# A change to a kernel

A Trainium2 kernel in raw Bass for eight cores. Each change is traced through the code before it is run; then its result is given, and at the end why.

## The inputs

From the reference program:

~~~python
kernel_name = 'mk_seq_preln_d1_jaxref_1024_a17713'
def setup_inputs(seed: int = 0):
    np.random.seed(seed)
    _w = jnp.asarray
    def _L0_attn_setup():
        import jax, jax.numpy as jnp
        import numpy as np
        import math
        N_HEADS = 16
        def _rope_tables(seq_len, head_dim):
            pos = jnp.arange(seq_len, dtype=jnp.float32)
            freqs = jnp.exp(jnp.arange(0, head_dim, 2, dtype=jnp.float32) * (-math.log(10000.0) / head_dim))
            angles = pos[:, None] * freqs[None, :]
            cos_emb = jnp.zeros((seq_len, head_dim), jnp.float32).at[:, 0::2].set(jnp.cos(angles))
            sin_emb = jnp.zeros((seq_len, head_dim), jnp.float32).at[:, 1::2].set(jnp.sin(angles))
            return (cos_emb, sin_emb)
        key = jax.random.key(seed)
        ks = jax.random.split(key, 5)
        B, S, D = (2, 2048, 1024)
        scale = 1.0 / math.sqrt(D)
        return {'x': jax.random.normal(ks[0], (B, S, D), jnp.float32), 'Wq': jax.random.normal(ks[1], (D, D), jnp.float32) * scale, 'Wk': jax.random.normal(ks[2], (D, D), jnp.float32) * scale, 'Wv': jax.random.normal(ks[3], (D, D), jnp.float32) * scale, 'Wo': jax.random.normal(ks[4], (D, D), jnp.float32) * scale}
    _L0_attn_in = _L0_attn_setup()
    def _L0_ffn_setup():
        import jax, jax.numpy as jnp
        import numpy as np
        EPS = 1e-05
        def rmsnorm(x):
            return x * jax.lax.rsqrt(jnp.mean(x * x, axis=-1, keepdims=True) + EPS)
        def act_quant(x):
            scale = 127.0 / jnp.clip(jnp.max(jnp.abs(x), axis=-1, keepdims=True), 1e-05)
            q = jnp.clip(jnp.round(x * scale), -128.0, 127.0) / scale
            return x + jax.lax.stop_gradient(q - x)
        def weight_quant(w):
            scale = 1.0 / jnp.clip(jnp.mean(jnp.abs(w)), 1e-05)
            q = jnp.clip(jnp.round(w * scale), -1.0, 1.0) / scale
            return w + jax.lax.stop_gradient(q - w)
        def bitlinear(x, w, b):
            xq = act_quant(rmsnorm(x))
            wq = weight_quant(w)
            return jnp.einsum('bsd,fd->bsf', xq, wq) + b
        key = jax.random.key(seed)
        k0, k1, k2 = jax.random.split(key, 3)
        B, S, D, F = (2, 8192, 1024, 4096)
        x = jax.random.normal(k0, (B, S, D), dtype=jnp.float32)
        w1 = jax.random.normal(k1, (F, D), dtype=jnp.float32) * (1.0 / np.sqrt(D))
        b1 = jnp.zeros((F,), dtype=jnp.float32)
        w2 = jax.random.normal(k2, (D, F), dtype=jnp.float32) * (1.0 / np.sqrt(F))
        b2 = jnp.zeros((D,), dtype=jnp.float32)
        return {'x': x, 'w1': w1, 'b1': b1, 'w2': w2, 'b2': b2}
    _L0_ffn_in = _L0_ffn_setup()
    _d = {
        "L0_attn_x": _L0_attn_in["x"],
        "L0_attn_Wq": _L0_attn_in["Wq"],
        "L0_attn_Wk": _L0_attn_in["Wk"],
        "L0_attn_Wv": _L0_attn_in["Wv"],
        "L0_attn_Wo": _L0_attn_in["Wo"],
        "L0_ffn_w1": _L0_ffn_in["w1"],
        "L0_ffn_b1": _L0_ffn_in["b1"],
        "L0_ffn_w2": _L0_ffn_in["w2"],
        "L0_ffn_b2": _L0_ffn_in["b2"],
    }
    _x0 = _d["L0_attn_x"]
    _d["L0_attn_x"] = jax.random.normal(jax.random.fold_in(jax.random.key(seed), 1), (4, 4096, 1024), dtype=_x0.dtype)
    del _x0
    return _d
~~~

## The kernel

This version passes the check below. Parts that the changes do not touch are left out, as marked.

~~~python
import math
from contextlib import ExitStack
import numpy as np
import concourse.bass as bass
import concourse.mybir as mybir
from concourse.bass_utils import run_bass_kernel_spmd
F32 = mybir.dt.float32
BF16 = mybir.dt.bfloat16
F16 = mybir.dt.float16
F8 = mybir.dt.float8e4
AF = mybir.ActivationFunctionType
ALU = mybir.AluOpType
AX = mybir.AxisListType.X
B, S, D, FF = 4, 4096, 1024, 4096
TQ = S // 2
NDC = D // 128
NP = 8
NTB = S // 512
NQB = TQ // 512
NKT = S // 128
NBLK = NQB * NP
NIT = NBLK * NKT
NTT = TQ // 128
EPS = 1e-5
RND = 1536.0
SCALE = 0.125
NE = 6
NKC = 9
# ... lines 29 to 39 stand in the diff
        self.slot = {}
# ... lines 41 to 51 stand in the diff
        self.slot[(kind, t, i)] = len(self.slot)
        if self.step < NSTEP:
            for _ in range(n):
                if self.free > 0:
                    self.free -= 1
                    self.burst[self.step] += 1
                    continue
                while self.credit <= 0:
                    self.step += 1
                    self.credit += self.share(self.step)
                if self.step >= NSTEP:
                    return
                self.ops[self.step] += 1
                self.credit -= cost
            self.slot_step[(kind, t, i)] = self.step
# ... lines 67 to 104 stand in the diff
        for t in range(t0 + 1, NTT):
            self.wo(t)
        for t in range(t0, NTT):
            self.rows_in(t, 0, 4)
            if t > t0:
                self.turn(t - 1)
# ... lines 111 to 117 stand in the diff
    nc = bass.Bass("TRN2", target_bir_lowering=False)
    def din(name, shape):
        return nc.dram_tensor(name, shape, F32, kind="ExternalInput").ap()
    x_tm = din("x_tm", [S, D])
    wqE = din("wqE", [D, 512])
    wkE = din("wkE", [D, 512])
    wvT = din("wvT", [D, D])
    woT = din("woT", [D, D])
    w1T = din("w1T", [D, FF])
    w2T = din("w2T", [FF, D])
    b1r = din("b1r", [1, FF])
    b2r = din("b2r", [1, D])
    cosT = din("cosT", [128, S])
    sinT = din("sinT", [128, S])
    eyef = din("eyef", [128, 128])
    hblk = din("hblk", [128, 128])
    y_out = nc.dram_tensor("y", [TQ, D], F32, kind="ExternalOutput").ap()
    kscr = nc.dram_tensor("kscr", [16, 32, 2, S], BF16).ap()
    qscr = nc.dram_tensor("qscr", [16, 32, 2, TQ], BF16).ap()
    vscr = nc.dram_tensor("vscr", [NP, 128, NKT, 128], BF16).ap()
    woscr = nc.dram_tensor("woscr", [D, D], BF16).ap()
    st_all = ExitStack()
    with st_all:
        def mk(stack, name, shape, dtype=F32):
            return stack.enter_context(nc.sbuf_tensor(name, shape, dtype))
        SEMS = [
            "sBAR", "dEYF", "dEYB", "dEYE", "dWk", "dWq", "dWv0", "dWv1", "dCS0",
            "dCS1", "dCS2", "dWOS",
            "dXa0", "dXa1", "dXa2", "dXa3", "dXa4", "dXa5", "dXa6", "dXa7",
            "dA0", "dA1", "dA2", "dA3", "aW1", "vST", "aR", "vZ", "gZ", "pZT", "aZT", "pKQ", "vKR",
            "aKS", "pN", "vN", "pV", "aVE", "dKS0", "dKS1", "dKS2", "dKS3", "dKS4",
# ... lines 149 to 155 stand in the diff
        ]
        SM = {n: st_all.enter_context(nc.semaphore(n)) for n in SEMS}
        eye_f = mk(st_all, "eye_f", [128, 128])
        eye_b = mk(st_all, "eye_b", [128, 128], BF16)
        eye_h = mk(st_all, "eye_h", [128, 128], F16)
        ones_f = mk(st_all, "ones_f", [128, 128])
        ones_b = mk(st_all, "ones_b", [128, 32], BF16)
        negG = mk(st_all, "negG", [128, NP])
        epsv = mk(st_all, "epsv", [128, 1])
        eps2v = mk(st_all, "eps2v", [128, 1])
        tinyv = mk(st_all, "tinyv", [128, 1])
        nrnd = mk(st_all, "nrnd", [128, 1])
        a1m = mk(st_all, "a1m", [128, 1])
        a2m = mk(st_all, "a2m", [128, 1])
        thr1 = mk(st_all, "thr1", [128, 1])
        nthr1 = mk(st_all, "nthr1", [128, 1])
        thr2 = mk(st_all, "thr2", [128, 1])
        nthr2 = mk(st_all, "nthr2", [128, 1])
        a1q = mk(st_all, "a1q", [128, 1])
        a2q = mk(st_all, "a2q", [128, 1])
        PS = st_all.enter_context(nc.psum_tensor("PS", [128, 4096], F32))
        block = st_all.enter_context(nc.Block())
        bar_k = [0]
        def barrier_all():
            k = bar_k[0] + 1
            def mkbar(e):
                e.drain().then_inc(SM["sBAR"], 1)
                e.wait_ge(SM["sBAR"], 5 * k)
# ... lines 184 to 189 left out
        Vp = [mk(st_all, "Vp0", [128, NKT, 128], BF16)]
        h = mk(st_all, "h", [128, FF])
        wst = [h[:, i * 1024:(i + 1) * 1024] for i in range(4)]
        WSEM = [SM[f"dWs{i}"] for i in range(4)]
# ... lines 194 to 225 left out
        KQ = []
        for kind in ("k", "q"):
            for i in range(4):
                KQ.append((0, kind, i))
# ... lines 230 to 250 left out
        def _(e):
            def load_rot(lo, hi, sem):
                e.dma_start(out=cos_s[:, lo:hi], in_=cosT[:, lo:hi]
                            ).then_inc(sem, 16)
                e.dma_start(out=sin_s[:, lo:hi], in_=sinT[:, lo:hi]
                            ).then_inc(sem, 16)
            def store_kq(n):
                tb, kind, i = KQ[n]
                scr = kscr if kind == "k" else qscr
# ... lines 260 to 265 left out
            def store_v(tb, lo, hi, sem):
                e.dma_start(out=vscr[lo:hi, :, 4 * tb:4 * tb + 4, :].rearrange(
                                "m p j d -> p m (j d)"),
                            in_=vst[tb % NVS][:, lo:hi, :, :].rearrange(
# ... lines 270 to 301 left out
            e.dma_start(out=Vp[0][:, NKT - 4:NKT, :],
                        in_=vscr[0, :, NKT - 4:NKT, :]
# ... lines 304 to 308 left out
        def _(e):
            def load_w(src, dst, sem):
                for hf in range(2):
                    e.dma_start(
                        out=dst[:, 4 * hf:4 * hf + 4, :],
                        in_=src[hf * 512:(hf + 1) * 512, :].rearrange(
# ... lines 315 to 326 left out
            for t in range(4, NKT):
# ... lines 328 to 335 left out
            for g in range(4):
                e.dma_start(out=wst[g], in_=w2T[g * 128:(g + 1) * 128, :]
                            ).then_inc(WSEM[g], 16)
# ... lines 339 to 343 left out
            e.dma_start(out=Vp[0][:, 0:NKT - 4, :],
                        in_=vscr[0, :, 0:NKT - 4, :]).then_inc(SM["dP1"], 16)
        @block.vector
        def _(e):
# ... lines 348 to 354 left out
            def stats(t):
                if t >= NKT:
# ... lines 357 to 366 left out
            def rot(n):
                tb, kind, i = KQ[n]
# ... lines 369 to 383 left out
            def normmax(n):
                tb, kind, i = KQ[n]
                dst = knm if kind == "k" else qnm
                e.wait_ge(SM["pN"], n + 1)
                e.reduce_max(dst[:, i, tb:tb + 1], bank(4 + n % 2), axis=AX
# ... lines 389 to 408 left out
            for n in range(8, NKQ):
                tb, kind, i = KQ[n]
                normmax(n - 3)
                rot(n)
                if kind == "k":
# ... lines 414 to 417 left out
            e.reduce_max(kqm[:, 0:4], knm[:], axis=AX)
            e.reduce_max(kqm[:, 4:8], qnm[:], axis=AX)
            e.wait_ge(SM["aW1"], 32)
            e.reduce_sum(w1s1[:], w1sum[:], axis=AX)
            e.drain().then_inc(SM["vG"], 1)
            e.wait_ge(SM["pG"], 1)
            e.reduce_max(g44[:], PS[0:4, 0:256].rearrange(
                "p (a b) -> p a b", b=64), axis=AX)
# ... lines 426 to 441 left out
        def _(e):
            e.wait_ge(SM["vG"], 1)
            def rstd(t):
                if t >= NKT:
# ... lines 446 to 452 left out
            def evac_z(t):
                if t >= NKT:
# ... lines 455 to 478 left out
            def load_x(t):
                if t >= NKT:
# ... lines 481 to 488 left out
            def load_w1(ch):
# ... lines 490 to 493 left out
                e.dma_start(
                    out=wst[ch % 4],
# ... lines 496 to 498 left out
            def w1abs(ch):
                e.wait_ge(ASEM[ch % 4], 16 * (ch // 4 + 1))
                e.activation(wst[ch % 4], wst[ch % 4], AF.Abs,
# ... lines 502 to 522 left out
            for tb in range(1, NTB - 1):
                for i in range(4):
# ... lines 525 to 537 left out
                    for _ in range(2 if (4 * (tb - 1) + i) % 3 == 2 else 1):
# ... lines 539 to 551 left out
        def _(e):
            e.wait_ge(SM["dEYB"], 16)
            def tr_z(t):
                if t >= NKT:
# ... lines 556 to 570 left out
            def proj_kq(n):
                tb, kind, i = KQ[n]
                w = wk_b if kind == "k" else wq_b
                if n in (0, 4):
                    e.wait_ge(SM["dWk" if kind == "k" else "dWq"], 32)
# ... lines 576 to 662 left out
        Vp.append(mk(st_all, "Vp1", [128, NKT, 128], BF16))
        Et = [mk(st_all, f"Et{i}", [128, 1024], BF16) for i in range(NE)]
        q1s = mk(st_all, "q1s", [128, D], F16)
        q1f = mk(st_all, "q1f", [128, NDC, 128], BF16)
        q2s = [mk(st_all, f"q2s{i}", [128, 1024], F16) for i in range(2)]
        q2f = mk(st_all, "q2f", [128, 32, 128], BF16)
        y1 = [mk(st_all, f"y1_{i}", [128, D]) for i in range(NY)]
        ctx = mk(st_all, "ctx", [128, NP, 512], BF16)
        b1b = mk(st_all, "b1b", [128, FF])
        b2b = mk(st_all, "b2b", [128, D])
        Dn = mk(st_all, "Dn", [128, 512])
        Cn = mk(st_all, "Cn", [128, 512])
        Tn = mk(st_all, "Tn", [128, 512])
        wgt = mk(st_all, "wgt", [128, 1024], BF16)
        w2sum = mk(st_all, "w2sum", [128, 32])
        w2s1 = mk(st_all, "w2s1", [128, 1])
        bs2 = mk(st_all, "bs2", [128, 2, 6])
        lnmv = mk(st_all, "lnmv", [128, 4, 2])
        mxn = mk(st_all, "mxn", [128, 4, 2])
        r2 = mk(st_all, "r2", [128, 4])
        s1c = mk(st_all, "s1c", [128, 4])
        k1c = mk(st_all, "k1c", [128, 4])
        c1o = mk(st_all, "c1o", [128, 4])
        tA = mk(st_all, "tA", [128, 4])
        tB = mk(st_all, "tB", [128, 4])
        ss4 = mk(st_all, "ss4", [128, 4])
        hm = mk(st_all, "hm", [128, 2])
        s2a = mk(st_all, "s2a", [128, 1])
        mx1 = mk(st_all, "mx1", [128, 1])
        rr = mk(st_all, "rr", [128, 1])
        am2 = mk(st_all, "am2", [128, 1])
# ... lines 694 to 699 stand in the diff
        def cV(b):
            return bank(6 if b < NP and b % 2 else 4)
        def cD(b):
            return bank(7 if b < NP and b % 2 else 5)
        SLOT = PLAN.slot
        K0 = SLOT[("wo", NTT - 4, 0)]
        TAIL_BANKS = [6 + K0 % 2, 6 + (K0 + 1) % 2, 0, 1, 2, 3, 4, 5]
        TAIL = range(NTT - 4, NTT)
        DONE = {}
        n_act = 0
        for (kind, t, i), k in SLOT.items():
            if kind == "t2" and t in TAIL:
                n_act += 1
                DONE[k] = (SM["aX"], n_act)
            else:
                DONE[k] = (SM["vX"], k + 1 - n_act)
        hk = [Kp[i].ap().bitcast(F32) for i in range(2)]
        qe = [Et[i].ap().bitcast(F16) for i in (4, 5)]
        def spare(t):
            return t in TAIL and t % 2 == 1
        def hs(t, lo, n):
            if spare(t):
                return hk[lo // 2048][:, lo % 2048:lo % 2048 + n]
            return h[:, lo:lo + n]
        def q2row(t, q):
            if t in TAIL and q >= 2:
                return qe[q - 2]
            return q2s[q % 2][:]
        def q2t(t):
            return Vp[0] if spare(t) else q2f
        q1b = q1s.ap().bitcast(BF16)
        q2b = [x.ap().bitcast(BF16) for x in q2s]
        DT2 = [SM["dT2a"], SM["dT2b"]]
        LATE = TAIL[0]
        def xbank(k):
            return bank(6 + k % 2 if k < K0 else TAIL_BANKS[(k - K0) % 8])
        @block.sync
        def _(e):
            def load_kvq(b):
                if b >= 2:
                    e.wait_ge(SM["pSC"], NKT * (b - 1))
                kv_pair(e, b, DK[b % 2])
                if b >= 2:
                    e.wait_ge(SM["pAV"], NKT * (b - 1))
                e.dma_start(out=Vp[b % 2][:], in_=vscr[b % NP]
# ... lines 745 to 751 stand in the diff
                e.dma_start(out=wo_v.rearrange("p (c f) -> p c f", f=1024)
                            [:, 0:NDC, :],
                            in_=woscr.rearrange("(c p) f -> p c f", p=128)
                            ).then_inc(SM["dWO"], 16)
            def flip1(t):
                e.wait_ge(SM["vQ1"], t + 1)
                if t:
                    e.wait_ge(SM["pX"], SLOT[("f1", t - 1, 7)] + 1)
                e.dma_start_transpose(q1f[:], q1b).then_inc(SM["dT1"], 16)
            def flip2(t, q):
                e.wait_ge(SM["vQ2"], 4 * t + q + 1)
                if t and q == 0:
                    e.wait_ge(SM["pX"], SLOT[("f2", t - 1, 1)] + 1)
                e.dma_start_transpose(q2f[:, 8 * q:8 * q + 8, :], q2b[q % 2]
                                      ).then_inc(DT2[q % 2], 16)
            load_kvq(1)
            for p in range(NSTEP):
                b, s = divmod(p, NKT // 2)
                if s == 0 and 1 <= b < NBLK - 1:
                    load_kvq(b + 1)
                    if b == 1:
                        e.dma_start(out=b1b[:], in_=b1r.partition_broadcast(128)
                                    ).then_inc(SM["dB"], 16)
                        e.dma_start(out=b2b[:], in_=b2r.partition_broadcast(128)
                                    ).then_inc(SM["dB"], 16)
                if p == STEPS - 1:
                    load_wo(0)
                if p == PLAN.ln[(p // STEPS - 1, 0)] if p >= STEPS else False:
                    flip1(4 * (p // STEPS - 1))
                for t in range(LATE):
                    if p == PLAN.gelu[t] and t % 4 < 3:
                        flip1(t + 1)
# ... lines 784 to 797 stand in the diff
                if g < 32 or g >= 64:
                    c = g % 32
                    e.dma_start(out=wst[g % 4],
                                in_=w2T[c * 128:(c + 1) * 128, :]
                                ).then_inc(WSEM[g % 4], 16)
                else:
                    c, q = divmod(g - 32, 4)
                    e.dma_start(out=wst[g % 4],
                                in_=w1T[c * 128:(c + 1) * 128,
                                        q * 1024:(q + 1) * 1024]
                                ).then_inc(WSEM[g % 4], 16)
            def load_x(fb):
                for t in range(4 * fb, 4 * fb + 4):
                    if t >= NY:
                        e.wait_ge(YS[t % NY], 16 * (t // NY))
                    e.dma_start(out=y1[t % NY][:],
                                in_=x_tm[t * 128:(t + 1) * 128, :]
                                ).then_inc(YL[t % NY], 16)
            def store_y(t):
                e.wait_ge(SM["vOUT"], t + 1)
# ... lines 818 to 823 stand in the diff
                e.tensor_tensor(y1[t % NY][:], y1[t % NY][:], b2b[:], ALU.add
                                ).then_inc(SM["gB2"], 1)
                if t >= 1:
                    store_y(t - 1)
                if t % 4 == 3 and t + 1 < NTT:
                    load_x(t // 4 + 1)
            store_y(NTT - 1)
            for i in range(NY):
                e.wait_ge(YS[i], 16 * len(range(i, NTT, NY)))
        @block.tensor
        def _(e):
            def score(it):
                b, j = divmod(it, NKT)
                K, Q = Kp[b % 2], Qp[b % 2]
                if it == 0:
                    e.wait_ge(SM["dP0"], 32)
                elif j == 0:
                    e.wait_ge(DK[b % 2], 32 * ((b + 1) // 2))
                if it >= 2:
                    e.wait_ge(SM["aEX"], it - 1)
                e.matmul(Sp[it % 2][:, 0:512], K[0:64, j * 128:(j + 1) * 128],
                         Q[0:64, :], start=True, stop=True,
                         tile_position=(0, 0), skip_group_check=True)
                e.matmul(Sp[it % 2][:, 512:1024],
                         K[64:128, j * 128:(j + 1) * 128], Q[64:128, :],
                         start=True, stop=True, tile_position=(64, 0),
                         skip_group_check=True).then_inc(SM["pSC"], 1)
            def values(it):
                b, j = divmod(it, NKT)
# ... lines 853 to 857 left out
                if j == 0:
                    if b >= 2:
                        e.wait_ge(SM["vEV"], b - 1 if b <= NP else b)
                    if b == 4:
                        e.wait_ge(SM["vW2s"], 2)
                e.wait_ge(SM["aEX"], it + 1)
                if it == NKT - 4:
                    e.wait_ge(SM["dV7"], 16)
                for r in range(4):
                    e.matmul(cV(b)[32 * r:32 * r + 32, :],
                             Vp[b % 2][:, j, 32 * r:32 * r + 32],
                             E[:, 512 * (r // 2):512 * (r // 2) + 512],
                             start=(j == 0), stop=(j == NKT - 1),
                             tile_position=(0, 32 * r), skip_group_check=True)
            def sums(it):
                b, j = divmod(it, NKT)
                for r in range(4):
                    E = Et[(it + r % 2) % NE]
                    mm = e.matmul(cD(b)[32 * r:32 * r + 32, :], ones_b[:],
                                  E[:, 512 * (r // 2):512 * (r // 2) + 512],
                                  start=(j == 0), stop=(j == NKT - 2),
                                  tile_position=(0, 32 * r),
                                  skip_group_check=True)
                    if r >= 2:
                        mm.then_inc(SM["pAV"], 1)
            def wait_slot(k):
                if 2 <= k < K0 + 2:
                    e.wait_ge(*DONE[k - 2])
                if k >= K0 + 8:
                    e.wait_ge(*DONE[k - 8])
            def side():
                for fb in range(NQB):
                    e.wait_ge(SM["vCTX"], NP * (fb + 1))
                    e.wait_ge(SM["dWO"], 16 * (fb + 1))
                    for w in range(4):
                        t = 4 * fb + w
                        yield from heads(t)
                        if t == LATE:
                            yield from turn1(t)
                    if fb == NQB - 1:
                        break
# ... lines 899 to 906 stand in the diff
                        yield from turn2(t - 1)
# ... lines 908 to 914 stand in the diff
                    yield from ffn2(NTT - 1, hf)
            def product(t, out, rows, w, start, stop):
                if t >= LATE:
                    return e.matmul(out, rows, w, start=start, stop=stop,
                                    skip_group_check=True)
                for r in range(4):
                    mm = e.matmul(out[32 * r:32 * r + 32, :],
                                  rows[:, 32 * r:32 * r + 32], w,
                                  start=start, stop=stop,
                                  tile_position=(0, 32 * r),
                                  skip_group_check=True)
                return mm
            def heads(t):
                w = t % 4
                for hf in range(2):
                    k = SLOT[("wo", t, hf)]
                    wait_slot(k)
                    for m in range(NP):
                        mm = product(
                            t, xbank(k), ctx[:, m, w * 128:(w + 1) * 128],
                            wo_v[:, m * 1024 + hf * 512:
                                 m * 1024 + hf * 512 + 512],
                            m == 0, m == NP - 1)
                        if m == NP - 1:
                            mm.then_inc(SM["pX"], 1)
                        yield
            def turn1(t):
# ... lines 942 to 944 left out
                for c in range(NDC):
# ... lines 946 to 950 left out
                    yield
            def ffn1(t, lo, hi):
                if t >= LATE:
# ... lines 954 to 956 left out
                for fc in range(lo, hi):
                    k = SLOT[("f1", t, fc)]
                    wait_slot(k)
                    for c in range(NDC):
# ... lines 961 to 966 left out
                        yield
            def turn2(t):
                for q in range(4):
# ... lines 970 to 972 left out
                    for c in range(8):
# ... lines 974 to 978 left out
                        yield
            def ffn2(t, hf):
                if hf == 0:
                    if t >= LATE:
                        e.wait_ge(*DONE[SLOT[("t2", t, 3)]])
                    else:
                        e.wait_ge(DT2[0], 32 * (t + 1))
                        e.wait_ge(DT2[1], 32 * (t + 1))
                k = SLOT[("f2", t, hf)]
                wait_slot(k)
                for fc in range(32):
                    mm = product(
                        t, xbank(k), q2t(t)[:, fc, :],
                        w2q[:, fc, hf * 512:(hf + 1) * 512],
                        fc == 0, fc == 31)
                    if fc == 31:
                        mm.then_inc(SM["pX"], 1)
                    yield
            units = side()
            score(0)
            for p in range(NSTEP):
                s = p % (NKT // 2)
                if p < STEPS:
# ... lines 1002 to 1006 left out
                if p > STEPS:
                    score(2 * p)
                if p != STEPS:
# ... lines 1010 to 1014 left out
                if p < STEPS:
                    score(2 * p + 2)
                if p == STEPS - 1:
                    score(2 * p + 3)
                for _ in range(PLAN.burst[p] + PLAN.ops[p]):
                    next(units)
                if p == 58:
                    e.wait_ge(SM["vW2s"], 1)
                    e.wait_ge(SM["vEV"], 3)
                    e.matmul(bank(4)[:, 0:1], ones_f[:], w2s1[:], start=True,
                             stop=True, skip_group_check=True
                             ).then_inc(SM["pW2s"], 1)
# ... lines 1027 to 1029 left out
            for _ in units:
                pass
        @block.scalar
        def _(e):
            def ln_chain(fb, part):
                w = slice(1, 4) if part else slice(0, 1)
                e.wait_ge(SM["vLN"], 2 * fb + part + 1)
# ... lines 1037 to 1041 left out
            def gelu(t):
                for hf in range(2):
                    e.wait_ge(*DONE[SLOT[("f1", t, 4 * hf + 3)]])
# ... lines 1045 to 1053 left out
            for it in range(NIT):
                p = it // 2
                m = (it // NKT) % NP
                if p >= STEPS and it % 2 == 0:
                    for (fb, part), step in PLAN.ln.items():
                        if p == step:
                            ln_chain(fb, part)
                    for t in range(NTT - 4):
                        if p == PLAN.gelu[t]:
                            gelu(t)
                        if p == PLAN.rms[t]:
# ... lines 1065 to 1073 left out
            for t in TAIL:
                gelu(t)
# ... lines 1076 to 1081 left out
                for q in range(4):
                    k = SLOT[("t2", t, q)]
                    e.wait_ge(SM["pX"], k + 1)
                    if q == 0:
                        e.wait_ge(SM["pX"], SLOT[("f2", t - 2, 1)] + 1)
                    e.activation(q2t(t)[:, 8 * q:8 * q + 8, :],
                                 xbank(k).bitcast(F16).rearrange(
                                     "p (c q) -> p c q", q=128),
                                 AF.Identity, bias=nrnd[:]
                                 ).then_inc(SM["aX"], 1)
        @block.vector
        def _(e):
            def ctx_copy(b):
                e.wait_ge(SM["pAV"], NKT * (b + 1))
                e.drain()
                e.tensor_copy(Dn[:], cD(b))
                e.tensor_copy(Cn[:], cV(b))
                e.drain().then_inc(SM["vEV"], 1)
                for r in range(4):
                    o = r ^ 1
                    e.tensor_copy(Tn[32 * r:32 * r + 32, :],
                                  Dn[32 * o:32 * o + 32, :])
                e.drain()
                e.tensor_tensor(Dn[:], Dn[:], Tn[:], ALU.add)
                e.drain()
            def ctx_recip(hf):
                e.reciprocal(Dn[:, hf * 256:(hf + 1) * 256],
                             Dn[:, hf * 256:(hf + 1) * 256])
            def ctx_mult(b):
                e.drain()
# ... lines 1112 to 1120 stand in the diff
                        e.drain()
                        e.reduce_sum(w2s1[:], w2sum[:], axis=AX
                                     ).then_inc(SM["vW2s"], 1)
                    return
                if g < 64:
                    c, q = divmod(g - 32, 4)
                    dst = w1q[:, c, q * 1024:(q + 1) * 1024]
                    th, nth = thr1, nthr1
                else:
# ... lines 1130 to 1139 stand in the diff
                e.wait_ge(SM["pW2s"], 1)
                e.tensor_scalar(a2m[:], bank(4)[:, 0:1], 1.0 / (D * FF), 1e-5,
                                ALU.mult, ALU.max)
                e.drain().then_inc(SM["vW2s"], 1)
                e.tensor_scalar(a2q[:], a2m[:], 1.0 / 127.0, None, ALU.mult)
                e.tensor_scalar(thr2[:], a2m[:], 0.5, None, ALU.mult)
                e.tensor_scalar(nthr2[:], a2m[:], -0.5, None, ALU.mult)
                e.drain()
            def ln_stats(t, w):
                yt = y1[t % NY]
                e.drain()
                for hf in range(2):
                    e.bn_stats(bs2[:, hf, :], yt[:, hf * 512:(hf + 1) * 512])
                e.reduce_max(mxn[:, w, 0:1], yt[:], axis=AX)
                e.tensor_reduce(mxn[:, w, 1:2], yt[:], AX, ALU.min)
                e.drain()
                e.bn_aggr(lnmv[:, w, :], bs2[:])
            def ln_scales(fb, part):
                w = slice(1, 4) if part else slice(0, 1)
                e.drain()
                e.tensor_tensor(tA[:, w], mxn[:, w, 0], lnmv[:, w, 0],
                                ALU.subtract)
                e.tensor_tensor(tB[:, w], lnmv[:, w, 0], mxn[:, w, 1],
                                ALU.subtract)
                e.drain()
                e.tensor_tensor(tA[:, w], tA[:, w], tB[:, w], ALU.max)
                e.wait_ge(SM["aLN"], 2 * fb + part + 1)
                e.drain()
# ... lines 1168 to 1183 left out
            def quant1(t):
                w = t % 4
                e.drain()
                if t:
                    e.wait_ge(SM["dT1"], 16 * min(t, LATE))
                q = e.tensor_scalar(q1s[:], y1[t % NY][:], s1c[:, w:w + 1],
                                    k1c[:, w:w + 1], ALU.mult, ALU.add)
                if t < LATE:
# ... lines 1192 to 1194 left out
            def h_stats(t, hf):
# ... lines 1196 to 1205 left out
                e.reduce_max(hm[:, hf:hf + 1], hs(t, hf * 2048, 2048), axis=AX,
                             apply_absolute_value=True)
            def h_sums(t):
# ... lines 1209 to 1211 left out
                e.reduce_sum(s2a[:], ss4[:], axis=AX).then_inc(SM["vSS"], 1)
                e.reduce_max(mx1[:], hm[:], axis=AX)
# ... lines 1214 to 1226 left out
            def quant2(t, q):
                e.drain()
                if t > LATE and q == 0:
                    e.wait_ge(SM["pX"], SLOT[("t2", t - 1, 3)] + 1)
                if t <= LATE and q < (4 if t < LATE else 2) and t + q // 2:
# ... lines 1232 to 1234 left out
                if t < LATE:
                    e.drain()
                    r = e.tensor_scalar(q2b[q % 2], q2row(t, q), RND, None,
                                        ALU.subtract)
                r.then_inc(SM["vQ2"], 1)
            def evac(kind, t, i):
                k = SLOT[(kind, t, i)]
                if kind == "wo":
                    yh = y1[t % NY][:, i * 512:(i + 1) * 512]
                    if i == 0:
                        e.wait_ge(YL[t % NY], 16 * (t // NY + 1))
                    e.wait_ge(SM["pX"], k + 1)
                    e.tensor_tensor(yh, xbank(k), yh, ALU.add
                                    ).then_inc(SM["vX"], 1)
                    if i == 1:
                        e.drain()
                        ln_stats(t, t % 4)
                        if t % 4 in (0, 3):
                            e.drain().then_inc(SM["vLN"], 1)
                elif kind == "t1":
                    e.wait_ge(SM["pX"], k + 1)
                    e.tensor_scalar(
                        q1f[:], xbank(k).bitcast(F16).rearrange(
                            "p (c q) -> p c q", q=128), RND, None,
                        ALU.subtract).then_inc(SM["vX"], 1)
                elif kind == "f1":
                    e.wait_ge(SM["pX"], k + 1)
                    e.scalar_tensor_tensor(
                        hs(t, i * 512, 512), xbank(k),
# ... lines 1264 to 1270 stand in the diff
            def norm_rows(fb, part):
                ln_scales(fb, part)
                if part == 0:
                    quant1(4 * fb)
            def quant_rows(t):
                h_scales(t)
                quant2(t, 0)
                quant2(t, 1)
            def ffn2_out(t, hf):
                k = SLOT[("f2", t, hf)]
                yh = y1[t % NY][:, hf * 512:(hf + 1) * 512]
                if hf == 0:
                    e.wait_ge(SM["gB2"], t + 1)
                e.wait_ge(SM["pX"], k + 1)
                e.scalar_tensor_tensor(yh, xbank(k), c2o[t % 2][:, 0:1], yh,
                                       ALU.mult, ALU.add
                                       ).then_inc(SM["vX"], 1)
                if hf == 1:
                    e.drain().then_inc(SM["vOUT"], 1)
            g = 0
            for p in range(NIT // 2):
                qb, ls = divmod(p, STEPS)
                s = p % (NKT // 2)
                if p >= NKT // 2:
                    b = p // (NKT // 2) - 1
                    if s == 1:
                        ctx_copy(b)
                    if s in (2, 3):
                        ctx_recip(s - 2)
# ... lines 1300 to 1306 stand in the diff
                        w2_scale()
# ... lines 1308 to 1313 stand in the diff
                for (fb, part), step in PLAN.ln.items():
# ... lines 1315 to 1328 stand in the diff
            ctx_recip(0)
            ctx_recip(1)
            ctx_mult(NBLK - 1)
            for u in SLOT:
                if u in PLAN.slot_step:
                    continue
                kind, t, i = u
                if kind == "f2" and i == 0 and t < NTT - 1:
                    h_stats(t + 1, 0)
                    h_stats(t + 1, 1)
                    h_sums(t + 1)
                    quant_rows(t + 1)
                    quant2(t + 1, 2)
                    quant2(t + 1, 3)
                if kind != "t2":
                    evac(*u)
                if kind == "wo" and i == 1 and t in (NTT - 4, NTT - 1):
                    norm_rows(NQB - 1, int(t == NTT - 1))
        barrier_all()
    return nc
def _rope_tables():
    pos = np.arange(S, dtype=np.float32)
    freqs = np.exp(np.arange(0, 64, 2, dtype=np.float32)
                   * np.float32(-math.log(10000.0) / 64.0)).astype(np.float32)
    ang = pos[:, None] * freqs[None, :]
    cosv = np.cos(ang).astype(np.float32).T
    sinv = np.sin(ang).astype(np.float32).T
    return np.tile(cosv, (4, 1)), np.tile(sinv, (4, 1))
_NC_CACHE = {}
def kernel(L0_attn_x, L0_attn_Wq, L0_attn_Wk, L0_attn_Wv, L0_attn_Wo,
           L0_ffn_w1, L0_ffn_b1, L0_ffn_w2, L0_ffn_b2):
    x = np.ascontiguousarray(np.asarray(L0_attn_x, dtype=np.float32))
    Wq = np.asarray(L0_attn_Wq, dtype=np.float32)
    Wk = np.asarray(L0_attn_Wk, dtype=np.float32)
    Wv = np.asarray(L0_attn_Wv, dtype=np.float32)
    Wo = np.asarray(L0_attn_Wo, dtype=np.float32)
    w1 = np.asarray(L0_ffn_w1, dtype=np.float32)
    b1 = np.asarray(L0_ffn_b1, dtype=np.float32)
# ... lines 1367 to 1380 left out
    def own_first(a, qh, axis):
        lo, hi = np.split(a, 2, axis=axis)
        pair = (hi, lo) if qh else (lo, hi)
        return np.ascontiguousarray(np.concatenate(pair, axis=axis))
# ... lines 1385 to 1388 left out
    for c in range(8):
        b, qh = c // 2, c % 2
        in_maps.append({
            "x_tm": own_first(x[b], qh, 0),
            "wqE": wqE_h, "wkE": wkE_h, "wvT": wvT_h, "woT": woT_h,
            "w1T": w1T_h, "w2T": w2T_h, "b1r": b1r_h, "b2r": b2r_h,
# ... lines 1395 to 1403 left out
~~~

## The check

Each version is built for the chip and then run in the instruction-level simulator with its race detector on. The run must end, and the outputs must be finite and agree with the reference within bounds. A version can fail by a data race, a semaphore race, a deadlock, NaN or inf, wrong values, a read of memory that it has not written, or a refusal by the build. The simulator fills memory that was never written with NaN and refuses most reads of bytes that still belong to an earlier tile.

## Change 1, to the kernel above

~~~diff
--- before.py
+++ after.py
@@ -29,11 +29,14 @@
 NVS = 3
 NY = 5
 STEPS = NP * NKT // 2
-RATE = 5.0
+NW = 84
+RATE = 3.8
 SHIFT = 3.6
 TR_COST = 0.4
 WO_STEP = 5
-BURST = 26
+WO_COST = 0.85
+LATE_FROM = 18
+BURST = 32
 NSTEP = NQB * STEPS
 class Plan:
     def __init__(self):
@@ -41,11 +44,15 @@
         self.slot_step = {}
         self.ops = [0] * NSTEP
         self.burst = [0] * NSTEP
-        self.ln, self.gelu, self.rms = {}, {}, {}
+        self.ln, self.gelu, self.stat = {}, {}, {}
+        self.rms, self.rms2 = {}, {}
         self.step, self.credit, self.free = STEPS, 0.0, 0
         for fb in range(NQB):
             self.one_block(fb)
         self.rows_out(NTT - 1)
+        n = 96 - NW
+        lo, hi = STEPS + LATE_FROM, self.rms[0] - 2
+        self.late = [lo + (hi - lo) * i // n for i in range(n)]
     def share(self, step):
         return RATE + {1: SHIFT, 2: -SHIFT}.get(step % (NKT // 2), 0.0)
     def new_slot(self, kind, t, i, n, cost):
@@ -67,38 +74,50 @@
     def not_before(self, step):
         if self.step < step:
             self.step, self.credit = step, self.share(step)
+    def free_step(self, step):
+        while step % (NKT // 2) in (14, 15, 0):
+            step += 1
+        return step
     def turn(self, t):
         for k in range(4):
             self.new_slot("t2", t, k, 8, TR_COST)
-    def rows_out(self, t):
-        for hf in range(2):
+    def rows_out(self, t, lo=0):
+        for hf in range(lo, 2):
             self.new_slot("f2", t, hf, 32, 1.0)
     def rows_in(self, t, lo, hi):
         for fc in range(lo, hi):
             self.new_slot("f1", t, fc, 8, 1.0)
     def wo(self, t):
         for hf in range(2):
-            self.new_slot("wo", t, hf, 8, 1.0)
+            self.new_slot("wo", t, hf, 8, WO_COST)
     def one_block(self, fb):
         self.not_before((fb + 1) * STEPS + WO_STEP)
         t0 = 4 * fb
         self.wo(t0)
-        self.ln[(fb, 0)] = self.step + 2
+        self.ln[(fb, 0)] = self.step + 3
         if fb == NQB - 1:
             return self.last_block()
         for t in range(t0 + 1, t0 + 4):
             self.wo(t)
-        self.ln[(fb, 1)] = self.step + 1
+        self.ln[(fb, 1)] = self.step + 3
         for t in range(t0, t0 + 4):
             self.rows_in(t, 0, 8)
-            g = self.step + 1
-            self.gelu[t], self.rms[t] = g, g + 6
+            g = self.gelu[t] = self.step + 1
+            self.stat[(t, 0)] = self.free_step(g + 1)
+            self.stat[(t, 1)] = self.free_step(self.stat[(t, 0)] + 1)
+            self.rms[t] = self.free_step(self.stat[(t, 1)] + 4)
             self.not_before(g)
             if t:
                 self.free = BURST
-                self.rows_out(t - 1)
-            self.not_before(g + 10)
-        assert self.rms[t0 + 3] + 3 < (fb + 2) * STEPS, self.rms
+                self.rows_out(t - 1, int(t == t0))
+            self.rms2[t] = self.free_step(max(self.rms[t] + 2, self.step + 1))
+            self.not_before(self.rms[t])
+        self.not_before(self.rms2[t] + 3)
+        self.new_slot("f2", t, 0, 32, 1.0)
+        for t in range(t0, t0 + 3):
+            assert self.slot_step[("f1", t + 1, 0)] > self.rms[t]
+            assert self.slot_step[("f1", t + 1, 4)] > self.rms2[t]
+        assert self.rms2[t0 + 3] + 1 < (fb + 2) * STEPS, self.rms2
     def last_block(self):
         t0 = NTT - 4
         self.new_slot("t1", t0, 0, 8, TR_COST)
@@ -111,7 +130,7 @@
             self.rows_in(t, 4, 8)
             if t + 1 < NTT:
                 self.new_slot("t1", t + 1, 0, 8, TR_COST)
-            self.rows_out(t - 1)
+            self.rows_out(t - 1, int(t == t0))
         self.turn(NTT - 1)
 PLAN = Plan()
 def build_nc():
@@ -149,7 +168,7 @@
             "dKS5", "dKS6", "dKS7", "dKS8", "dKS9",
             "dVS0", "dVS1", "dVS2", "dVS7", "dV7", "dP0", "dP1", "dHB", "vG", "pG", "aG",
             "dK0", "dK1", "dV0", "dV1", "pSC", "aEX", "pAV", "vEV", "vCTX",
-            "dB", "dWs0", "dWs1", "dWs2", "dWs3", "vWq", "vW2s", "pW2s",
+            "dB", "dWs0", "dWs1", "dWs2", "dWs3", "dWl0", "dWl1", "vWq", "vW2s", "pW2s",
             "dWO", "dT1", "dT2a", "dT2b", "dXr0", "dXr1", "dXr2", "dXr3", "dXr4", "dXr5",
             "pX", "vX", "aX", "aSQ", "vLN", "aLN", "vQ1", "gB2", "aGE", "vSS", "aRR",
             "vQ2", "vOUT", "dY0", "dY1", "dY2", "dY3", "dY4", "dY5",
@@ -694,6 +713,9 @@
         s2c = mk(st_all, "s2c", [128, 1])
         c2o = [mk(st_all, f"c2o{i}", [128, 1]) for i in range(2)]
         wo_v = h.ap().bitcast(BF16)
+        late = [q2f.ap().rearrange("p c q -> p (c q)").bitcast(F32)
+                [:, i * 1024:(i + 1) * 1024] for i in range(2)]
+        LSEM = [SM["dWl0"], SM["dWl1"]]
         YL = [SM[f"dXr{i}"] for i in range(NY)]
         YS = [SM[f"dY{i}"] for i in range(NY)]
         Sp = [PS[:, 0:1024], PS[:, 1024:2048]]
@@ -745,7 +767,7 @@
                             ).then_inc(DV[b % 2], 16)
             def load_wo(fb):
                 if fb == 0:
-                    e.wait_ge(SM["vWq"], 96)
+                    e.wait_ge(SM["vWq"], NW)
                     e.wait_ge(SM["dWOS"], 16)
                 else:
                     e.wait_ge(SM["vQ2"], 4 * 4 * fb)
@@ -784,14 +806,14 @@
                     if p == PLAN.rms[t]:
                         flip2(t, 0)
                         flip2(t, 1)
-                    if p == PLAN.rms[t] + 2:
+                    if p == PLAN.rms2[t]:
                         flip2(t, 2)
                         flip2(t, 3)
-                    if p == PLAN.rms[t] + 3 and t % 4 == 3:
+                    if p == PLAN.rms2[t] + 1 and t % 4 == 3:
                         load_wo(t // 4 + 1)
         @block.gpsimd
         def _(e):
-            for g in range(4, 96):
+            for g in range(4, NW):
                 e.wait_ge(SM["vWq"], g - 3)
                 if g == 64:
                     e.dma_start(out=woscr, in_=woT).then_inc(SM["dWOS"], 16)
@@ -818,6 +840,12 @@
                 e.dma_start(out=y_out[t * 128:(t + 1) * 128, :],
                             in_=y1[t % NY][:]).then_inc(YS[t % NY], 16)
             load_x(0)
+            for g in range(NW, 96):
+                if g >= NW + 2:
+                    e.wait_ge(SM["vWq"], g - 1)
+                e.dma_start(out=late[g % 2],
+                            in_=w2T[(g - 64) * 128:(g - 63) * 128, :]
+                            ).then_inc(LSEM[g % 2], 16)
             e.wait_ge(SM["dB"], 32)
             for t in range(NTT):
                 e.wait_ge(SM["vQ1"], t + 1)
@@ -899,8 +927,9 @@
                     for t in range(4 * fb, 4 * fb + 4):
                         yield from ffn1(t, 0, 8)
                         if t:
-                            for hf in range(2):
+                            for hf in range(int(t % 4 == 0), 2):
                                 yield from ffn2(t - 1, hf)
+                    yield from ffn2(4 * fb + 3, 0)
                 for t in TAIL:
                     yield from ffn1(t, 0, 4)
                     if t > LATE:
@@ -908,7 +937,7 @@
                     yield from ffn1(t, 4, 8)
                     if t + 1 < NTT:
                         yield from turn1(t + 1)
-                    for hf in range(2):
+                    for hf in range(int(t == LATE), 2):
                         yield from ffn2(t - 1, hf)
                 yield from turn2(NTT - 1)
                 for hf in range(2):
@@ -1112,9 +1141,14 @@
                 e.tensor_tensor(ctx[:, b % NP, :], Cn[:], Dn[:], ALU.mult
                                 ).then_inc(SM["vCTX"], 1)
             def w_chunk(g):
-                e.wait_ge(WSEM[g % 4], 16 * (g // 4 + 1))
+                if g < NW:
+                    e.wait_ge(WSEM[g % 4], 16 * (g // 4 + 1))
+                    src = wst[g % 4]
+                else:
+                    e.wait_ge(LSEM[g % 2], 16 * ((g - NW) // 2 + 1))
+                    src = late[g % 2]
                 if g < 32:
-                    e.reduce_sum(w2sum[:, g:g + 1], wst[g % 4], axis=AX,
+                    e.reduce_sum(w2sum[:, g:g + 1], src, axis=AX,
                                  apply_absolute_value=True
                                  ).then_inc(SM["vWq"], 1)
                     if g == 31:
@@ -1130,10 +1164,10 @@
                     dst = w2q[:, g - 64, :]
                     th, nth = thr2, nthr2
                 e.drain()
-                e.tensor_scalar(wgt[:], wst[g % 4], nth[:, 0:1], None,
+                e.tensor_scalar(wgt[:], src, nth[:, 0:1], None,
                                 ALU.is_lt)
                 e.drain()
-                e.scalar_tensor_tensor(dst, wst[g % 4], th[:, 0:1], wgt[:],
+                e.scalar_tensor_tensor(dst, src, th[:, 0:1], wgt[:],
                                        ALU.is_gt, ALU.subtract,
                                        saturate=False).then_inc(SM["vWq"], 1)
             def w2_scale():
@@ -1264,7 +1298,7 @@
                         c1o[:, t % 4:t % 4 + 1],
                         b1b[:, i * 512:(i + 1) * 512], ALU.mult,
                         ALU.add).then_inc(SM["vX"], 1)
-                    if i == 1 and t % 4 < 3:
+                    if i == 3 and t % 4 < 3:
                         quant1(t + 1)
                 else:
                     ffn2_out(t, i)
@@ -1300,7 +1334,7 @@
                     if s == 4:
                         ctx_mult(b)
                 if qb == 0:
-                    while g < 96 and 4 * g < 3 * (ls + 1):
+                    while g < NW and 4 * g < 3 * (ls + 1):
                         w_chunk(g)
                         g += 1
                     if ls == 60:
@@ -1308,6 +1342,10 @@
                     continue
                 if p == STEPS:
                     e.wait_ge(SM["dB"], 32)
+                if p in PLAN.late:
+                    for _ in range(PLAN.late.count(p)):
+                        w_chunk(g)
+                        g += 1
                 for u, step in PLAN.slot_step.items():
                     if step == p:
                         evac(*u)
@@ -1315,14 +1353,14 @@
                     if p == step:
                         norm_rows(fb, part)
                 for t in range(NTT - 4):
-                    if p == PLAN.gelu[t] + 1:
+                    if p == PLAN.stat[(t, 0)]:
                         h_stats(t, 0)
-                    if p == PLAN.gelu[t] + 2:
+                    if p == PLAN.stat[(t, 1)]:
                         h_stats(t, 1)
                         h_sums(t)
                     if p == PLAN.rms[t]:
                         quant_rows(t)
-                    if p == PLAN.rms[t] + 2:
+                    if p == PLAN.rms2[t]:
                         quant2(t, 2)
                         quant2(t, 3)
             ctx_copy(NBLK - 1)
~~~

### Trace

1. Hunks, in order.
 - Constants: new NW=84, WO_COST and LATE_FROM; RATE and BURST altered.
 - Plan: new `stat`, `rms2` and `late` tables; `free_step`; `rows_out(t, lo)`. f2(t0+3, 0) moves to the end of `one_block`, leaving hf 1 for the next block or for `last_block`.
 - Semaphores dWl0 and dWl1.
 - `late`: two F32 views of q2f.
 - Sync: load_wo(0) waits vWq at NW; flip2 of q=2,3 goes at `rms2`; load_wo goes at rms2+1.
 - GpSimd: the main loop stops at 84, and 12 late loads follow load_x(0).
 - PE `side()`: the f2 order follows the plan.
 - Vector: `w_chunk` selects `src`; quant1 moves from i==1 to i==3; late chunks are added; the stats steps move. The vector tail loop after the last `ctx_mult` is not in the diff.

2. Late staging size. q2f is [128, 32, 128] BF16, 8192 bytes a partition, or 2048 F32. `[:, i * 1024:(i + 1) * 1024]` for i = 0, 1 covers it exactly. Row index: g=84 reads w2T rows 2560 to 2687, and the old formula c = 84 % 32 = 20 gives the same rows. g=95 ends at row 4096. The operands are F32 SBUF, as wst was. This closes.

3. Late handshake. g=84 and 85 load without a slot wait, into buffers the kernel has not yet used. g=86 waits vWq >= 85, so chunk 84 is finished and late[0] is free. g=95 waits 94, so chunk 93 has released late[1]. Vector waits LSEM at 16*((g-84)//2+1): 16 for g=84, 32 for g=86, 96 for g=95. Could two DMAs share one LSEM in flight? Load 86 is issued only after chunk 84, which already waited for 16. The Trainium skill's DMA page warns about shared semaphores; here the two are serialized. This closes.

4. Does flip2(0, 0) overwrite late data still being read? `hi = self.rms[0] - 2`, and every late step is below hi. quant_rows(0) runs on the vector engine at rms[0], begins quant2 with `e.drain()`, and only then increments vQ2, which flip2 waits for. All 12 chunks precede it. The w2q reads by ffn2(0, 0) wait for DT2 and so inherit the same order. This closes.

5. h as wst and as wo_v. `while g < NW and 4 * g < 3 * (ls + 1)` reaches g=84 at ls=112, and vWq becomes 84. `load_wo(0)` waits 84, so the last wst read (chunk 83) is done, and later chunks do not use h. This closes.

6. h reuse between tiles. quant_rows(t) at rms[t] reads the first half of the row; quant2(t, 2) and (t, 3) at rms2[t] read the second. f1(t+1, 0) is paced after `not_before(self.rms[t])`, and eight products at a share of about 3.8 end later than rms[t]. The asserts demand the strict order for f1(t+1, 0) and f1(t+1, 4). load_wo waits vQ2 at 16*fb, which includes q=3 of the last tile. This closes.

7. quant1(t+1) at f1(t, 3). flip1(t+1) waits vQ1 >= t+2 at step gelu[t], after f1(t, 7), so the increment comes earlier in the vector stream. In the tail, `turn1(t + 1)` on PE comes after ffn1(t, 4, 8), and f1(t, 3) can be evacuated without it. No cycle there.

8. Slot order, PE against plan. In a block: heads for four tiles, f1(t), f2(t-1, …) from hf = int(t is the block's first), then f2(t0+3, 0). `side()` yields the same. In the last block both give f1(12, 0..3), f1(12, 4..7), t1(13), f2(11, 1), then f1(13, 0..3), t2(12), f1(13, 4..7), t1(14), f2(12, 0), f2(12, 1). Orders agree. K0 is SLOT[("wo", 12, 0)], and slot K0-1 is now ("f2", 11, 0), whose DONE is a vX count, so K0+1 waits for it. Banks close.

9. The vector work that hangs on f2 units in the tail. In the main loop, h_stats, h_sums and quant_rows run only for `for t in range(NTT - 4)`, tiles 0 to 11. Tiles 12 to 15 get them only in the final loop:
 `if u in PLAN.slot_step: continue`
 `if kind == "f2" and i == 0 and t < NTT - 1: h_stats(t + 1, 0)` and so on to `quant2(t + 1, 3)`.
 For tile 12 the trigger is u = ("f2", 11, 0). Before the change, rows_out(11) stood in `last_block`, after f1(12, 7), with step at least 4*128+5 = 517. That is beyond NSTEP = 512, so the unit was not in slot_step and the trigger fired after f1(12).

10. Where does ("f2", 11, 0) stand now? It is made by `self.new_slot("f2", t, 0, 32, 1.0)` at the end of one_block(2), before wo(12). There are two cases.
 - It ends below step 512: it is in slot_step, the final loop continues past it, and the main loop evacuates it through `ffn2_out` alone. The next f2 unit of the tail is (11, 1), with i = 1, which does not fire. The next trigger is (12, 0), for tile 13. Tile 12 never gets h_stats, h_sums, h_scales or quant2.
 - It does not end below 512: it fires in the tail, but before the wo(12) and f1(12) evacuations, so statistics of h for tile 12 are asked for before h holds it. gelu(12) on ACT waits for DONE of f1(12, 3), which only a later vector instruction supplies.

11. Is tile 12 served elsewhere? The printed `evac` branches for wo, t1, f1 and f2 contain no h_stats or quant2, and `norm_rows` calls only ln_scales and quant1. The final loop is printed in full, and no hunk touches it. The suspicion stands.

12. Consequence of the first case. PE runs f1(13, 0..3), then turn2(12), which transposes q2row(12, q). Its wait line is left out, but every tile's quant2 ends with `r.then_inc(SM["vQ2"], 1)`. After tile 11 the count is 48, and rows of tile 12 would need 49 to 52. The next vQ2 increments come from quant2(13), fired at u = ("f2", 12, 0). Before that unit, the vector loop must evacuate f1(13, 4), which waits pX for a product PE issues after turn2(12). PE waits for vector and vector waits for PE. ACT's tail statistics for tile 12 similarly lack their vSS increment. In the second case vector asks for tile 12's row before producing it, also a cycle if h_stats waits for gelu, whose lines are partly left out.

13. Weighing. The staging in q2f, the semaphores, h reuse and slot order close. The moved f2(11, 0) takes away the only trigger for tile 12's quantization, on every schedule. The exact wait in turn2 is unseen; without one it would read stale data instead, but a consumer across engines needs a wait, here likely on vQ2. The forecast is that the kernel runs through attention and then hangs in the tail, with PE waiting in turn2(12).

Verdict before the run: it deadlocks (chance of passing: 3 in 100).

### Result

The version deadlocked.

~~~text
DeadlockException: Deadlock detected!
simulate(): machine quiescent with 5 timeline(s) still parked — deadlock:
  Core 0: ACT waits for DVE, DVE waits for ACT.
  Core 0: ACT is stuck at I-25043 (EventSemaphore, just before kernel.py:1066): vLN (Sem192) is 6 and must be >= 7. DVE I-27231 (Drain, just before kernel.py:1194) would add 1, but comes 45 instructions after I-27186, where DVE is stuck; 1 more instruction would add to it.
  Core 0: DVE is stuck at I-27186 (EventSemaphore, just before kernel.py:1240): aGE (Sem196) is 24 and must be >= 25. ACT I-25052 (Activation, kernel.py:1075) would add 1, but comes 9 instructions after I-25043, where ACT is stuck; 7 more instructions would add to it.
  Core 0: PL is stuck at I-3565 (EventSemaphore, just before kernel.py:852): vQ1 (Sem194) is 12 and must be >= 13. DVE I-27254 (TensorScalarPtr, kernel.py:1223) would add 1, but comes 68 instructions after I-27186, where DVE is stuck; 3 more instructions would add to it.
  Core 0: PE is stuck at I-20905 (EventSemaphore, just before kernel.py:947): vX (Sem189) is 142 and must be >= 143. DVE I-27217 (TensorScalarPtr, kernel.py:1319) would add 1, but comes 31 instructions after I-27186, where DVE is stuck; 53 more instructions would add to it.
  Core 0: SP is stuck at I-27510 (EventSemaphore, just after kernel.py:774): sBAR (Sem100) is 6 and must be >= 10. PL I-27513 (Drain) would add 1, but comes 24 instructions after I-3565, where PL is stuck; 3 more instructions would add to it.
~~~

## Trying a fix

Steps 9 and 10 (second case) hold. ("f2", 11, 0), slot 142, fires `h_stats(t + 1, 0)` before its own evacuation and before wo(12): DVE waits for aGE 25 at 24. ACT needs vLN 7, and PE needs vX 143. Tile 12's trigger must follow f1(12, 7), as ("f2", 11, 1) does.

~~~diff
--- before.py
+++ after.py
@@ -1372,5 +1372,6 @@
                     continue
                 kind, t, i = u
-                if kind == "f2" and i == 0 and t < NTT - 1:
+                if (kind == "f2" and i == int(t == LATE - 1)
+                        and t < NTT - 1):
                     h_stats(t + 1, 0)
                     h_stats(t + 1, 1)
~~~

Vector now evacuates f2(11, 0), wo(12) and all of f1(12) before asking for tile 12's statistics. ACT can then advance vLN and aGE, and quant2(12) precedes f2(11, 1)'s evacuation, so turn2(12) can be fed. c2o alternates, so tile 11's scale survives. Later triggers stay at i == 0. The slot numbers do not change. The remaining risk is a race or wrong value in the new staging and schedule, which the deadlock hid, partly behind left-out waits. Chance of passing: 80 in 100.

The patched version passed the check.

The pass confirms that moving tile 12's trigger to ("f2", 11, 1) clears the deadlock and that no race or wrong value lay behind it in this check; the patched version was not run on a chip. The patch cures the fault, adds no wait and gives up no part of the change. The text before the run says that ACT can advance vLN; it is the vector engine that raises vLN, in the "wo" branch of `evac`, and ACT that waits for it and then raises aGE. It would also hold if f2(11, 0) ended below step 512, since (11, 1) stays in the tail.

## Why change 1 failed

A wait must not precede, in its engine's order, what its increment depends on. Here the final loop of the vector engine runs the next tile's statistics ahead of an f2 unit's evacuation, so that unit must follow the next tile's f1 units. The old plan kept f2(11, 0) after f1(12, 7), which protected the unchanged line. A chip runs the same waits, so it would hang too (not run).

The trace in hindsight. The verdict of a deadlock was right. It rested on the wrong one of step 10's two cases, though the moved trigger is the real origin. Step 10 decided it; its second case, "asked for before h holds it", is what happened.

Step 5 says "g=84 at ls=112". Since 4 * 83 = 332 < 3 * 111 = 333, it is ls=110.

Step 13 says the move "takes away the only trigger"; the trigger fired, too early. It also says "PE waiting in turn2(12)"; PE waits in wo(12, 1).

Step 12 leaned on left-out wait lines of turn2 and h_stats. The result settles that h_stats waits on aGE.

To carry over. When a scheduled unit moves earlier in a plan, check every other loop that keys work on that unit: work for the next tile triggered by it must still come after the instructions that produce that tile's data.
